# A change to a kernel

A Trainium2 kernel in raw Bass. Each change is traced through the code before it is run; then its result is given, and at the end why.

## The inputs

From the reference program:

~~~python
kernel_name = 'mk_conv_preact_d1_conv_nchw256_r2_d849b3'
_drawn_inputs = setup_inputs
def setup_inputs(seed: int=0):
    np.random.seed(seed)
    _w = jnp.asarray
    def _rec_inputs():
        import jax
        import jax.numpy as jnp
        _gk = jax.random.key(seed)
        x = -0.0002091 + 1 * jax.random.normal(jax.random.fold_in(_gk, 1), (32, 128, 56, 56), jnp.float32)
        return x
    x = _rec_inputs()
    def _L0_conv_setup():
        import jax, jax.numpy as jnp
        import numpy as np
        THRESHOLD = 0.05
        def _quantize(weight, Wp, Wn):
            max_val = jnp.max(jnp.abs(weight))
            safe_max = jnp.where(max_val > 0, max_val, jnp.ones_like(max_val))
            w_norm = jnp.where(max_val > 0, weight / safe_max, weight)
            delta = THRESHOLD * jnp.max(jnp.abs(w_norm))
            tern = jnp.where(w_norm > delta, 1.0, jnp.where(w_norm < -delta, -1.0, 0.0)).astype(weight.dtype)
            wq = jnp.where(tern > 0, Wp[0] * tern, jnp.where(tern < 0, Wn[0] * tern, tern))
            return wq
        key = jax.random.key(seed)
        k1, k2, k3 = jax.random.split(key, 3)
        x = jax.random.normal(k1, (32, 128, 56, 56), dtype=jnp.float32)
        weight = jax.random.normal(k2, (128, 128, 3, 3), dtype=jnp.float32) * 0.05
        bias = jax.random.normal(k3, (128,), dtype=jnp.float32) * 0.01
        Wp = jnp.ones((1,), dtype=jnp.float32)
        Wn = jnp.ones((1,), dtype=jnp.float32)
        return {'x': x, 'weight': weight, 'bias': bias, 'Wp': Wp, 'Wn': Wn}
    _L0_conv_all = _L0_conv_setup()
    _L0_conv_in = {k: v for k, v in _L0_conv_all.items() if k in ('weight', 'bias', 'Wp', 'Wn')}
    del _L0_conv_all
    return {'x': x, 'L0_conv_weight': _L0_conv_in['weight'], 'L0_conv_bias': _L0_conv_in['bias'], 'L0_conv_Wp': _L0_conv_in['Wp'], 'L0_conv_Wn': _L0_conv_in['Wn']}
def setup_inputs(seed=0):
    import zlib
    import numpy as np
    out = dict(_drawn_inputs(seed))
    spreads = {}
    factors = {'L0_conv_bias': 174.019}
    for name, (base, spread) in spreads.items():
        noise = np.random.default_rng([zlib.crc32(name.encode()), seed]).standard_normal(out[name].shape)
        drawn = base * np.exp(spread * noise) if base else spread * noise
        out[name] = jnp.asarray(drawn.astype(out[name].dtype))
    for name, factor in factors.items():
        out[name] = (out[name] * factor).astype(out[name].dtype)
    return out
~~~

## The kernel

This version passes the check below. Parts that the changes do not touch are left out, as marked.

~~~python
from contextlib import ExitStack
import concourse.bass as bass
from concourse import mybir
P = 128
GROUPS = 32
EPS = 1e-5
THRESHOLD = 0.05
NORM_SCALE = 256.0
X_BUFS = 4
HALVES = 2
C, D, A, B = range(4)
EVEN, ODD = range(2)
BANKS = 4
VAR_COL, MEAN_COL = 510, 511
HI, LO = range(2)
PSUM_BANK = 512
WARM_UP = 6
TURNS = (0.5, -0.5, -1.0)
ALU = mybir.AluOpType
ACT = mybir.ActivationFunctionType
F16 = mybir.dt.float16
F32 = mybir.dt.float32
I32 = mybir.dt.int32
AX_X = mybir.AxisListType.X
def conv_preact_kernel(nc, x, weight, bias, wp, wn, out):
    N_IMG, CH, H, W = x.shape
    TAPS = 3
    PAIRS = W // 2
    ROWS = H // HALVES
    COLS = ROWS * PAIRS
    BANK_ROWS = H // BANKS
    BANK_COLS = BANK_ROWS * PAIRS
    FIRST_ROWS = ROWS + 1
    GROUP_N = CH // GROUPS * H * W
    assert CH == P and weight.shape == (P, P, TAPS, TAPS) and H % HALVES == 0 and W % 2 == 0
    assert N_IMG % X_BUFS == 0 and N_IMG >= 2 * X_BUFS
    assert H % BANKS == 0 and BANKS % HALVES == 0 and BANK_COLS <= VAR_COL and TAPS * P <= PSUM_BANK
    x_dram = x.rearrange("n c h w -> n c (h w)")
    out_dram = out.rearrange("n c h w -> n c (h w)")
    with ExitStack() as ctx:
        def sb(name, shape, dt=F32):
            return ctx.enter_context(nc.sbuf_tensor(name, shape, dt))
        def sem(name):
            return ctx.enter_context(nc.semaphore(name))
# ... lines 45 to 49 left out
        d_sb = sb("d_sb", [P, BANKS, BANK_ROWS, PAIRS])
        y_sb = [sb(f"y{b}", [P, H, W]) for b in range(X_BUFS)]
        junk = sb("junk", [P, H * W], F16)
        w_raw = y_sb[1][:].rearrange("p h w -> p (h w)")[:, 0:P * TAPS * TAPS]
        w_pos = sb("w_pos", [P, P, TAPS, TAPS], F16)
        w_neg = sb("w_neg", [P, P, TAPS, TAPS], F16)
        w_lhsT = sb("w_lhsT", [P, 4, TAPS, P], F16)
        turn = sb("turn", [P, len(TURNS), P], F16)
        ident = sb("ident", [P, P])
        group_mean = sb("group_mean", [P, P])
        w_absmax = sb("w_absmax", [P, 1])
        w_max = sb("w_max", [P, 1])
        above = sb("above", [P, 1])
        below = sb("below", [P, 1])
        bias_sb = sb("bias_sb", [P, 1])
        wp_sb = sb("wp_sb", [P, 1])
        wn_sb = sb("wn_sb", [P, 1])
        equal = sb("equal", [P, 1])
        differ = sb("differ", [1, 1], I32)
        no_bias = sb("no_bias", [P, 1])
        root_of_zero = sb("root_of_zero", [P, 1])
        out_scale = sb("out_scale", [P, 2, 2])
        sums = sb("sums", [P, X_BUFS, 2])
        first_sum = sb("first_sum", [P, 1])
        negmean = sb("negmean", [P, X_BUFS])
        neg2mean = sb("neg2mean", [P, X_BUFS])
        neg_var = sb("neg_var", [P, X_BUFS])
        std = sb("std", [P, X_BUFS])
        rstd0 = sb("rstd0", [P, X_BUFS])
        newton = sb("newton", [P, X_BUFS])
        norm_scale = sb("norm_scale", [P, X_BUFS])
        even_ps = ctx.enter_context(nc.psum_tensor("even_rows", [P, BANKS * PSUM_BANK], F32))
        odd_ps = ctx.enter_context(nc.psum_tensor("odd_rows", [P, BANKS * PSUM_BANK], F32))
        STATS_BANK = (BANKS - 1) * PSUM_BANK
        var_ps = odd_ps[:, STATS_BANK + VAR_COL:STATS_BANK + VAR_COL + 1]
        stats_ps = odd_ps[:, STATS_BANK + VAR_COL:STATS_BANK + MEAN_COL + 1]
        mean_ps = odd_ps[:, STATS_BANK + MEAN_COL:STATS_BANK + MEAN_COL + 1]
        def product_ps(odd, b0=0, b1=BANKS):
            banks = (odd_ps if odd else even_ps)[:].rearrange("p (b c) -> p b c", c=PSUM_BANK)
            return banks[:, b0:b1, 0:BANK_COLS].rearrange("p b (r w) -> p b r w", w=PAIRS)
        x_loaded = [sem(f"x_loaded{b}") for b in range(X_BUFS)]
# ... lines 91 to 105 left out
        scale_ready = sem("scale_ready")
        zero_ready = sem("zero_ready")
        w_ternary = sem("w_ternary")
        w_turned = sem("w_turned")
# ... lines 110 to 113 left out
        sumsq_ready = sem("sumsq_ready")
        var_summed = sem("var_summed")
        var_ready = sem("var_ready")
        std_ready = sem("std_ready")
        rstd_ready = sem("rstd_ready")
        newton_ready = sem("newton_ready")
# ... lines 120 to 135 left out
        def wait(eng, s, value):
            if not (isinstance(value, int) and value <= 0):
                eng.wait_ge(s, value)
        class Image:
            def __init__(self, q, j):
                self.buf = j % X_BUFS
                self.turn = q + j // X_BUFS
                self.pair = j % 2
                self.q, self.j = q, j
            def count(self, per=1, plus=0):
                return self.q * (per * X_BUFS) + (self.j * per + plus)
            def half(self, h, per=1, plus=0):
                return self.count(HALVES * per, h * per + plus)
        def slots(p, eng, emit, ahead=3):
            q0 = p * N_IMG // X_BUFS
            def edge_slot(k):
                emit(*[Image(q0, k + d) if 0 <= k + d < N_IMG else None for d in range(-1, ahead)])
            for k in range(-1, X_BUFS):
                edge_slot(k)
            with eng.Fori(q0, q0 + N_IMG // X_BUFS - 2) as q:
                for j in range(X_BUFS, 2 * X_BUFS):
                    emit(*[Image(q, j + d) for d in range(-1, ahead)])
            for k in range(N_IMG - X_BUFS, N_IMG + 1):
                edge_slot(k)
        w_max_ps = odd_ps[:, PSUM_BANK:PSUM_BANK + P]
        def turned_ps(j):
            ps, bank = {C: (even_ps, 0), D: (even_ps, 1), A: (odd_ps, 2), B: (odd_ps, 3)}[j]
            return ps[:, bank * PSUM_BANK:bank * PSUM_BANK + TAPS * P]
        def plane_of(img, j):
            return other_c if j == C and img.pair else plane[j]
        def sum_of(img):
            k = (img.buf - 1) % X_BUFS
            return sums[:, k, 1:2]
        def b_slice(img):
            return slice(img.buf, img.buf + 1)
        def part(img, j, which):
            return parts[:, img.pair, j, which]
        def first_rows(t, h):
            return t[:, h * FIRST_ROWS:FIRST_ROWS + h * (H - FIRST_ROWS), :]
        def columns(t, odd):
            return t[:].rearrange("p h (w o) -> p h w o", o=2)[:, :, :, odd]
        def columns_of(t, b0, b1, odd):
            return t[:].rearrange("p (b r) (w o) -> p b r w o", b=BANKS, o=2)[:, b0:b1, :, :, odd]
        block = ctx.enter_context(nc.Block())
        @block.sync
        def _(sp):
            def run(p):
                def half_of(t, h):
                    return t[:, ROWS * h:ROWS * (h + 1), :].rearrange("p h w -> p (h w)")
                def in_dram(t, img, h):
                    return t[img.count(plus=-p * N_IMG)][:, h * 2 * COLS:(h + 1) * 2 * COLS]
                def residuals(img, h):
                    by_vector = img.buf == X_BUFS - 1 or h == 1 and img.buf == X_BUFS - 2
                    return (img.turn + 1) * 16 - 16 * p * by_vector
                def load(img, h, first=False):
                    loaded = half_x_loaded if first and h == 0 else x_loaded[img.buf]
                    sp.dma_start(half_of(x_sb[img.buf], h), in_dram(x_dram, img, h)).then_inc(loaded, 16)
                def x_free(img):
                    for of in plane_ready + [edges_ready, sumsq_ready]:
                        sp.wait_ge(of, img.count(plus=1 - X_BUFS))
                def store(img, h, by_vector=False):
                    if by_vector:
                        sp.wait_ge(half_residual_added, 1)
                    else:
                        sp.wait_ge(residual_added[img.buf][h], residuals(img, h))
                    sp.dma_start(in_dram(out_dram, img, h), half_of(y_sb[img.buf], h)).then_inc(y_stored[img.buf][h], 16)
                def store_last(img):
                    for of in first_rows_done:
                        sp.wait_ge(of, p + 1)
                    sp.dma_start(in_dram(out_dram, img, 0), half_of(y_sb[img.buf], 0)).then_inc(y_stored[img.buf][0], 16)
                    y = y_sb[img.buf][:].rearrange("p h w -> p (h w)")
                    to = out_dram[img.count(plus=-p * N_IMG)]
                    cut = 2 * COLS + 2 * BANK_COLS
                    for of in last_rows_done:
                        sp.wait_ge(of, p + 1)
                    sp.dma_start(to[:, 2 * COLS:cut], y[:, 2 * COLS:cut]).then_inc(y_stored[img.buf][1], 16)
                    sp.wait_ge(even_done, img.count(plus=1))
                    sp.wait_ge(odd_done, img.count(plus=1))
                    sp.dma_start(to[:, cut:], y[:, cut:]).then_inc(last_rows_stored, 16)
                def load_last_output(img):
                    for of in plane_ready + [edges_ready, sumsq_ready]:
                        sp.wait_ge(of, img.count(plus=1))
                    for h in range(HALVES):
                        sp.dma_start(half_of(x_sb[img.buf], h), in_dram(out_dram, img, h)).then_inc(last_output_loaded, 16)
                def emit(prev, now, nxt, far, third, fourth):
                    if nxt and not now:
                        for img in (nxt, far, third, fourth):
                            if img.buf != nxt.buf or img is nxt:
                                if p == 0 and img is far:
                                    sp.wait_ge(w_loaded, 16)
                                load(img, 0, first=img is nxt)
                                load(img, 1, first=img is nxt)
                    if now and fourth:
                        x_free(fourth)
                        load(fourth, 0)
                        load(fourth, 1)
                    if prev and now:
                        store(prev, 0)
                        store(prev, 1, by_vector=p == 0 and not nxt)
                    elif prev:
                        store_last(prev)
                    if p and now and nxt and not far:
                        load_last_output(nxt)
                slots(p, sp, emit, ahead=5)
            def all_stored(p):
                for b in range(X_BUFS):
                    for h in range(HALVES):
                        sp.wait_ge(y_stored[b][h], (p + 1) * N_IMG // X_BUFS * 16)
                sp.wait_ge(last_rows_stored, 16 * (p + 1))
# ... lines 245 to 252 left out
        def _(pool):
# ... lines 254 to 264 left out
            nc.gpsimd.affine_select(out=g, in_=g, compare_op=ALU.is_ge, fill=0.0, base=per - 1,
                                    pattern=[[per, GROUPS], [0, per]], channel_multiplier=-1).then_inc(consts_ready, 1)
            for i, by in enumerate(TURNS):
                nc.gpsimd.affine_select(out=turn[:, i], in_=turn[:, i], compare_op=ALU.not_equal, fill=by, base=0,
                                        pattern=[[-1, P]], channel_multiplier=1).then_inc(consts_ready, 1)
            def run(p):
                def difference_b(img, h):
                    rows = slice(h * ROWS, (h + 1) * ROWS)
                    even = columns(x_sb[img.buf], EVEN)
                    ins = nc.gpsimd.tensor_tensor(plane[B][:, rows, 0:PAIRS - 1], even[:, rows, 0:PAIRS - 1],
                                                  even[:, rows, 1:], ALU.subtract)
                    if h:
                        ins.then_inc(plane_ready[B], 1)
                def first_half_b(img, now):
                    pool.wait_ge(x_loaded[img.buf], img.turn * 32 + 32)
                    wait(pool, lo_ready[B], img.count())
                    if now:
                        wait(pool, product_done[A], now.half(1, 1, 1))
                        if now.j:
                            pool.wait_ge(lo_ready[C], img.count(plus=1))
                    else:
                        pool.wait_ge(var_ready, img.count(plus=1))
                    difference_b(img, 0)
                def second_half_b(img, prev):
                    if prev:
                        wait(pool, product_done[B], prev.half(1, 1, 1))
                        pool.wait_ge(lo_ready[D], img.count(plus=1))
                    else:
                        pool.wait_ge(plane_ready[A], img.count(plus=1))
                    difference_b(img, 1)
                def add_residual(img, h):
                    written = img.count(plus=1)
                    if not isinstance(written, int):
                        written = pool.to_reg(written)
                    pool.wait_ge(consts_ready, 2 + len(TURNS))
                    pool.wait_ge(even_done, written)
                    pool.wait_ge(odd_done, written)
                    y = y_sb[img.buf][:, ROWS * h:ROWS * (h + 1), :].rearrange("p h w -> p (h w)")
                    of = (out_dram if p else x_dram)[img.count(plus=-p * N_IMG)][:, h * 2 * COLS:(h + 1) * 2 * COLS]
                    pool.dma_start(y, of, accum_op=ALU.add).then_inc(residual_added[img.buf][h], 16)
                def emit(prev, now, nxt, far):
                    if now:
                        second_half_b(now, prev)
                    if prev and now:
                        add_residual(prev, 0)
                        if nxt or p:
                            add_residual(prev, 1)
                    if nxt:
                        first_half_b(nxt, now)
                slots(p, pool, emit)
            run(0)
            pool.wait_ge(flag_ready, 1)
            with pool.If(pool.value_load(differ[0:1, 0:1], min_val=0, max_val=1) != 0):
                run(1)
        @block.scalar
        def _(act):
            act.dma_start(w_raw, weight.rearrange("o i h w -> o (i h w)")).then_inc(w_loaded, 16)
            act.dma_start(wp_sb[:], wp.rearrange("(a b) -> a b", a=1).broadcast_to([P, 1])).then_inc(scalars_loaded, 16)
            act.dma_start(wn_sb[:], wn.rearrange("(a b) -> a b", a=1).broadcast_to([P, 1])).then_inc(scalars_loaded, 16)
            act.dma_start(bias_sb[:], bias.rearrange("(c a) -> c a", a=1)).then_inc(bias_loaded, 16)
            act.wait_ge(zero_ready, 1)
            nc.scalar.activation(root_of_zero[:], no_bias[:], ACT.Sqrt)
            def run(p):
                def copy_c(img):
                    if p == 0:
                        act.wait_ge(scale_ready, 1)
                        act.wait_ge(bias_loaded, 16)
                    act.wait_ge(product_done[C], img.half(HALVES - 1, 1, 1))
                    wait(act, odd_done, img.count())
                    nc.scalar.activation(c_sb[:], product_ps(EVEN), ACT.Identity, bias=(no_bias if p else bias_sb)[:, 0:1],
                                         scale=out_scale[:, p, 0:1]).then_inc(c_ready, 1)
                def copy_d(img):
                    act.wait_ge(product_done[D], img.half(HALVES - 1, 1, 1))
                    wait(act, even_done, img.count())
                    nc.scalar.activation(d_sb[:], product_ps(ODD), ACT.Identity, bias=(no_bias if p else bias_sb)[:, 0:1],
                                         scale=out_scale[:, p, 1:2]).then_inc(d_ready, 1)
                def make_hi(img, j):
                    act.wait_ge(scale_of_x_ready, img.count(plus=1))
                    act.wait_ge(plane_ready[j], img.count(plus=1))
                    if j in (A, B):
                        act.wait_ge(edges_ready, img.count(plus=1))
                    wait(act, product_done[j], img.count(HALVES, -HALVES))
                    nc.scalar.activation(part(img, j, HI), plane_of(img, j)[:], ACT.Copy,
                                         scale=norm_scale[:, b_slice(img)]).then_inc(hi_ready[j], 1)
                def centre(img):
                    act.wait_ge(sum_ready, img.count(plus=1))
                    act.wait_ge(negmean_ready, img.count(plus=1))
                    c = plane_of(img, C)
                    nc.scalar.activation(c[:], c[:], ACT.Identity,
                                         bias=neg2mean[:, b_slice(img)]).then_inc(plane_ready[C], 1)
                def make_first_hi(img):
                    act.wait_ge(scale_of_x_ready, img.count(plus=1))
                    act.wait_ge(plane_ready[C], img.count(plus=1))
                    wait(act, product_done[C], img.count(HALVES, -HALVES))
                    for h, ready in ((0, half_hi_ready), (1, hi_ready[C])):
                        nc.scalar.activation(first_rows(part(img, C, HI), h), first_rows(plane_of(img, C), h), ACT.Copy,
                                             scale=norm_scale[:, b_slice(img)]).then_inc(ready, 1)
                def take_mean(img):
                    if img.j in (0, 2, 3):
                        act.wait_ge(mean_summed, 3 * p + max(img.j, 1))
                    else:
                        act.wait_ge(var_summed, img.count())
                    b = b_slice(img)
                    nc.scalar.activation(neg2mean[:, b], mean_ps, ACT.Copy, scale=2.0)
                    nc.scalar.activation(negmean[:, b], mean_ps, ACT.Copy).then_inc(negmean_ready, 1)
                def edges(img):
                    act.wait_ge(negmean_ready, img.count(plus=1))
                    for j in (A, B):
                        wait(act, lo_ready[j], img.count())
                    xs, bias = x_sb[img.buf], negmean[:, b_slice(img)]
                    nc.scalar.activation(plane[A][:, :, 0], xs[:, :, 1], ACT.Identity, bias=bias)
                    nc.scalar.activation(plane[B][:, :, PAIRS - 1], xs[:, :, W - 2], ACT.Identity,
                                         bias=bias).then_inc(edges_ready, 1)
                def sum_squares(img):
                    act.wait_ge(negmean_ready, img.count(plus=1))
                    nc.scalar.activation(junk[:], x_sb[img.buf][:].rearrange("p h w -> p (h w)"), ACT.Square,
                                         bias=negmean[:, b_slice(img)],
                                         accum_out=sums[:, img.buf, 0:1]).then_inc(sumsq_ready, 1)
                def root(img):
                    act.wait_ge(var_ready, img.count(plus=1))
                    nc.scalar.activation(std[:, b_slice(img)], neg_var[:, b_slice(img)], ACT.Sqrt,
                                         scale=-1.0).then_inc(std_ready, 1)
                def emit(prev, now, nxt, far):
                    first_slot, second_slot = not now and not prev, now and not prev
                    third_slot = prev and prev.j == 0
                    if first_slot:
                        take_mean(nxt)
                        sum_squares(nxt)
                        centre(nxt)
                        root(nxt)
                        take_mean(far)
                        edges(nxt)
                        make_first_hi(nxt)
                        make_hi(nxt, D)
                    elif second_slot:
                        sum_squares(nxt)
                        make_hi(now, A)
                        copy_c(now)
                        root(nxt)
                        make_hi(now, B)
                        copy_d(now)
                        centre(nxt)
                        make_hi(nxt, C)
                        make_hi(nxt, D)
                        edges(nxt)
                    elif third_slot:
                        take_mean(nxt)
                        sum_squares(nxt)
                        copy_c(now)
                        make_hi(now, A)
                        root(nxt)
                        make_hi(now, B)
                        copy_d(now)
                        centre(nxt)
                        make_hi(nxt, C)
                        take_mean(far)
                        centre(far)
                        make_hi(nxt, D)
                        edges(nxt)
                        make_hi(nxt, A)
                        sum_squares(far)
                    elif now:
                        make_hi(now, B)
                        copy_c(now)
                        if nxt:
                            root(nxt)
                        if far:
                            take_mean(far)
                            centre(far)
                        if nxt:
                            make_hi(nxt, C)
                        copy_d(now)
                        if nxt:
                            make_hi(nxt, D)
                            edges(nxt)
                            make_hi(nxt, A)
                        if far:
                            sum_squares(far)
                slots(p, act, emit)
            run(0)
            act.wait_ge(flag_ready, 1)
            with act.If(act.value_load(differ[0:1, 0:1], min_val=0, max_val=1) != 0):
                for h in range(HALVES):
                    act.wait_ge(y_stored[1][h], N_IMG // X_BUFS * 16)
                act.dma_start(w_raw, weight.rearrange("o i h w -> o (i h w)")).then_inc(w_loaded, 16)
                run(1)
        @block.vector
        def _(dve):
            nc.vector.memset(no_bias[:], 0.0).then_inc(zero_ready, 1)
            steps = [0]
            def step(ins):
                steps[0] += 1
                ins.then_inc(w_step, 1)
                dve.wait_ge(w_step, steps[0])
            pos = w_pos[:].rearrange("p c h w -> p (c h w)")
            neg = w_neg[:].rearrange("p c h w -> p (c h w)")
            def local_max():
                dve.wait_ge(w_loaded, 16)
                nc.vector.tensor_reduce(w_absmax[:], w_raw, AX_X, ALU.max,
                                        apply_absolute_value=True).then_inc(w_max_local, 1)
            def ternary_weights():
                dve.wait_ge(w_max_turned, 1)
                step(nc.vector.tensor_reduce(w_max[:], w_max_ps, AX_X, ALU.max))
                nc.vector.tensor_scalar(above[:], w_max[:], THRESHOLD, None, ALU.mult)
                nc.vector.tensor_scalar(below[:], w_max[:], -THRESHOLD, None, ALU.mult).then_inc(w_step, 1)
                steps[0] += 1
                dve.wait_ge(scalars_loaded, 32)
                step(nc.vector.tensor_tensor(equal[:], wp_sb[:], wn_sb[:], ALU.is_equal))
                step(nc.vector.tensor_scalar(neg, w_raw, below[:], equal[:], ALU.is_lt, ALU.mult))
                nc.vector.scalar_tensor_tensor(pos, w_raw, above[:], neg, ALU.is_gt, ALU.subtract).then_inc(w_ternary, 1)
            def negative_weights():
                dve.wait_ge(w_loaded, 32)
                dve.wait_ge(w_ternary, 1)
                nc.vector.tensor_scalar(neg, w_raw, below[:], None, ALU.is_lt).then_inc(w_ternary, 1)
            def output_scales():
                nc.vector.tensor_tensor(differ[:], wp_sb[0:1, :], wn_sb[0:1, :], ALU.not_equal).then_inc(flag_ready, 1)
                nc.vector.tensor_scalar(out_scale[:, 0, 0:1], wp_sb[:], 1.0 / NORM_SCALE, None, ALU.mult)
                nc.vector.tensor_scalar(out_scale[:, 0, 1:2], wp_sb[:], -1.0 / NORM_SCALE, None, ALU.mult)
                nc.vector.tensor_scalar(out_scale[:, 1, 0:1], wn_sb[:], -1.0 / NORM_SCALE, None, ALU.mult)
                nc.vector.tensor_scalar(out_scale[:, 1, 1:2], wn_sb[:], 1.0 / NORM_SCALE, None, ALU.mult).then_inc(scale_ready, 1)
            def run(p):
                def turned_weights(js):
                    for j in js:
                        wait(dve, product_done[j], p * N_IMG * HALVES)
                        dve.wait_ge(w_turned, 4 * p + j + 1)
                        nc.vector.tensor_copy(w_lhsT[:, j].rearrange("p k c -> p (k c)"), turned_ps(j)).then_inc(w_ready, 1)
                def plane_free(img, j):
                    dve.wait_ge(x_loaded[img.buf], img.turn * 32 + 32)
                    wait(dve, lo_ready[j], img.count())
                def make_c(img):
                    dve.wait_ge(x_loaded[img.buf], img.turn * 32 + 32)
                    wait(dve, lo_ready[C], img.count(plus=-1))
                    xs = x_sb[img.buf]
                    nc.vector.scalar_tensor_tensor(plane_of(img, C)[:], columns(xs, EVEN), 1.0, columns(xs, ODD), ALU.mult, ALU.add,
                                                   accum_out=sum_of(img)).then_inc(sum_ready, 1)
                def make_first_c(img, h):
# ... lines 501 to 506 left out
                    ins = nc.vector.scalar_tensor_tensor(plane_of(img, C)[:, rows], columns(xs, EVEN)[:, rows], 1.0, columns(xs, ODD)[:, rows],
                                                         ALU.mult, ALU.add,
                                                         accum_out=sum_of(img) if h else first_sum[:])
                    if h == 0:
                        ins.then_inc(x_loaded[img.buf], 16)
                    else:
                        ins.then_inc(sum_ready, 1)
                def make_first_d(img, h):
                    plane_free(img, D)
                    rows = slice(h * ROWS, (h + 1) * ROWS)
                    ins = nc.vector.tensor_tensor(plane[D][:, rows], columns(x_sb[img.buf], ODD)[:, rows],
                                                  columns(x_sb[img.buf], EVEN)[:, rows], ALU.subtract)
                    if h:
                        ins.then_inc(plane_ready[D], 1)
                def make_d(img):
                    plane_free(img, D)
                    xs = x_sb[img.buf]
                    nc.vector.tensor_tensor(plane[D][:], columns(xs, ODD), columns(xs, EVEN),
                                            ALU.subtract).then_inc(plane_ready[D], 1)
                def make_a(img):
                    plane_free(img, A)
                    odd = columns(x_sb[img.buf], ODD)
                    nc.vector.tensor_tensor(plane[A][:, :, 1:], odd[:, :, 1:], odd[:, :, 0:PAIRS - 1],
                                            ALU.subtract).then_inc(plane_ready[A], 1)
                def variance(img):
                    dve.wait_ge(var_summed, img.count(plus=1))
                    by = (NORM_SCALE / 2) ** -2
                    nc.vector.tensor_scalar(neg_var[:, b_slice(img)], var_ps, by, -EPS * by,
                                            ALU.mult, ALU.add).then_inc(var_ready, 1)
                def first_rstd(img):
                    b = b_slice(img)
                    dve.wait_ge(std_ready, img.count(plus=1))
                    nc.vector.reciprocal(rstd0[:, b], std[:, b]).then_inc(rstd_ready, 1)
                def newton_factor(img):
                    b = b_slice(img)
                    dve.wait_ge(rstd_ready, img.count(plus=1))
                    nc.vector.tensor_scalar(newton[:, b], rstd0[:, b], rstd0[:, b], neg_var[:, b],
                                            ALU.mult, ALU.mult).then_inc(newton_ready, 1)
                def scale_of_x(img):
                    b = b_slice(img)
                    dve.wait_ge(newton_ready, img.count(plus=1))
                    nc.vector.tensor_scalar(norm_scale[:, b], newton[:, b], 3.0, rstd0[:, b],
                                            ALU.add, ALU.mult).then_inc(scale_of_x_ready, 1)
                def rstd_of_x(img):
                    first_rstd(img)
                    newton_factor(img)
                    scale_of_x(img)
                def make_lo(img, j):
                    dve.wait_ge(hi_ready[j], img.count(plus=1))
                    nc.vector.scalar_tensor_tensor(part(img, j, LO), plane_of(img, j)[:], norm_scale[:, b_slice(img)],
                                                   part(img, j, HI), ALU.mult, ALU.subtract).then_inc(lo_ready[j], 1)
                def make_first_lo(img):
                    for h, hi, lo in ((0, half_hi_ready, half_lo_ready), (1, hi_ready[C], lo_ready[C])):
                        dve.wait_ge(hi, p + 1 if h == 0 else img.count(plus=1))
                        nc.vector.scalar_tensor_tensor(first_rows(part(img, C, LO), h), first_rows(plane_of(img, C), h),
                                                       norm_scale[:, b_slice(img)], first_rows(part(img, C, HI), h),
                                                       ALU.mult, ALU.subtract).then_inc(lo, 1)
                def output_rows(img, odd):
                    prod, other, ready, done = ((A, d_sb, d_ready, even_done), (B, c_sb, c_ready, odd_done))[odd]
                    dve.wait_ge(product_done[prod], img.half(HALVES - 1, 1, 1))
                    dve.wait_ge(ready, img.count(plus=1))
                    for h in range(HALVES):
                        wait(dve, y_stored[img.buf][h], img.turn * 16)
                    nc.vector.scalar_tensor_tensor(columns_of(y_sb[img.buf], 0, BANKS, odd), product_ps(odd),
                                                   out_scale[:, p, 0:1], other[:], ALU.mult, ALU.add).then_inc(done, 1)
                def add_half_residual(img):
                    dve.wait_ge(x_loaded[img.buf], img.turn * 32 + 32)
                    dve.wait_ge(even_done, img.count(plus=1))
                    dve.wait_ge(odd_done, img.count(plus=1))
                    y, x = [t[img.buf][:, ROWS:2 * ROWS, :] for t in (y_sb, x_sb)]
                    nc.vector.tensor_tensor(y, y, x, ALU.add).then_inc(half_residual_added, 1)
                def add_last_residual(img, h, odd):
                    if p:
                        dve.wait_ge(last_output_loaded, 32)
                    t, ready = ((d_sb, d_ready), (c_sb, c_ready))[odd]
                    dve.wait_ge(ready, img.count(plus=1))
                    b = slice(2 * h, 2 * h + 2)
                    nc.vector.tensor_tensor(t[:, b], t[:, b], columns_of(x_sb[img.buf], 2 * h, 2 * h + 2, odd), ALU.add).then_inc(last_residual, 1)
                def last_output_rows(img, b0, b1, odd, done):
                    prod, other = ((A, d_sb), (B, c_sb))[odd]
                    if b1 % 2:
                        dve.wait_ge(last_bank_done[odd], p + 1)
                    else:
                        dve.wait_ge(product_done[prod], img.half(b1 // 2 - 1, 1, 1))
                    dve.wait_ge(last_residual, 4 * p + 2 * (b0 // 2) + odd + 1)
                    wait(dve, y_stored[img.buf][b0 // 2], img.turn * 16)
                    nc.vector.scalar_tensor_tensor(columns_of(y_sb[img.buf], b0, b1, odd), product_ps(odd, b0, b1), out_scale[:, p, 0:1], other[:, b0:b1],
                                                   ALU.mult, ALU.add).then_inc(done, 1)
                def emit(prev, now, nxt, far):
                    first_slot, second_slot = not now and not prev, now and not prev
                    third_slot = prev and prev.j == 0
                    if first_slot:
                        if p == 0:
                            local_max()
                        make_first_c(nxt, 0)
                        make_first_c(nxt, 1)
                        if p == 0:
                            ternary_weights()
                        make_c(far)
                        make_first_d(nxt, 0)
                        variance(nxt)
                        turned_weights((C, D))
                        rstd_of_x(nxt)
                        make_first_d(nxt, 1)
                        make_first_lo(nxt)
                    elif second_slot:
                        make_lo(now, D)
                        make_a(now)
                        turned_weights((A, B))
                        if p == 0:
                            output_scales()
                        variance(nxt)
                        make_lo(now, A)
                        make_d(nxt)
                        rstd_of_x(nxt)
                        make_lo(now, B)
                        output_rows(now, EVEN)
                        make_lo(nxt, C)
                        make_c(far)
                        make_lo(nxt, D)
                    elif now and nxt:
                        output_rows(prev, ODD)
                        if third_slot:
                            make_a(now)
                        if far:
                            make_c(far)
                        if third_slot:
                            variance(nxt)
                        make_lo(now, A)
                        if not third_slot:
                            variance(nxt)
                        make_d(nxt)
                        rstd_of_x(nxt)
                        make_lo(now, B)
                        make_a(nxt)
                        make_lo(nxt, C)
                        output_rows(now, EVEN)
                        make_lo(nxt, D)
                    elif now:
                        output_rows(prev, ODD)
                        make_lo(now, A)
                        make_lo(now, B)
                        if p == 0:
                            add_half_residual(prev)
                        for odd in (EVEN, ODD):
                            add_last_residual(now, 0, odd)
                        last_output_rows(now, 0, 2, EVEN, first_rows_done[EVEN])
                        last_output_rows(now, 0, 2, ODD, first_rows_done[ODD])
                        for odd in (EVEN, ODD):
                            add_last_residual(now, 1, odd)
                        last_output_rows(now, 2, 3, EVEN, last_rows_done[EVEN])
                        last_output_rows(now, 2, 3, ODD, last_rows_done[ODD])
                        last_output_rows(now, 3, 4, EVEN, even_done)
                        last_output_rows(now, 3, 4, ODD, odd_done)
                slots(p, dve, emit)
# ... lines 662 to 666 left out
        def _(pe):
            def run(p):
                def turn_max():
                    pe.wait_ge(w_max_local, 1)
                    nc.tensor.transpose(w_max_ps, w_absmax[:].broadcast_to([P, P]), ident[:]).then_inc(w_max_turned, 1)
                def turn_weights(of):
                    pe.wait_ge(w_ternary, p + 1)
                    taps = {C: ((0, 0), (1, 0), (2, 0)), D: ((0, 1), (1, 0), (2, 1)), A: ((0, 2),), B: ((2, 2),)}
                    for j in of:
                        for kh in range(TAPS):
                            for n, (kw, t) in enumerate(taps[j]):
                                ins = nc.tensor.matmul(turned_ps(j)[:, kh * P:(kh + 1) * P],
                                                       (w_neg if p else w_pos)[:, :, kh, kw], turn[:, t],
                                                       start=n == 0, stop=n == len(taps[j]) - 1)
                        ins.then_inc(w_turned, 1)
                def warm_up():
                    for _ in range(WARM_UP):
                        nc.tensor.matmul(odd_ps[:, 0:TAPS * P], turn[:, 0],
                                         turn[:].rearrange("p k c -> p (k c)"), start=True, stop=True)
                def sum_first_mean(img):
                    pe.wait_ge(sum_ready, img.count(plus=1))
                    nc.tensor.matmul(mean_ps, group_mean[:], first_sum[:], start=True, stop=False)
                    nc.tensor.matmul(mean_ps, group_mean[:], sum_of(img), start=False,
                                     stop=True).then_inc(mean_summed, 1)
                def sum_mean(img, start):
                    pe.wait_ge(sum_ready, img.count(plus=1))
                    nc.tensor.matmul(mean_ps, group_mean[:], sum_of(img), start=start, stop=True,
                                     skip_group_check=not start).then_inc(mean_summed, 1)
                def sum_stats(img, ahead):
                    pe.wait_ge(sumsq_ready, img.count(plus=1))
                    if ahead:
                        pe.wait_ge(sum_ready, ahead.count(plus=1))
                        nc.tensor.matmul(stats_ps, group_mean[:], sums[:, img.buf, :], start=True,
                                         stop=True).then_inc(var_summed, 1)
                    else:
                        nc.tensor.matmul(var_ps, group_mean[:], sums[:, img.buf, 0:1], start=True,
                                         stop=True).then_inc(var_summed, 1)
                def sum_var(img, start):
                    pe.wait_ge(sumsq_ready, img.count(plus=1))
                    nc.tensor.matmul(var_ps, group_mean[:], sums[:, img.buf, 0:1], start=start, stop=True,
                                     skip_group_check=not start).then_inc(var_summed, 1)
                def multiply(img, prod, b, done=None):
                    odd = prod in (D, B)
                    for kh, which in ((1, HI), (0, HI), (0, LO), (2, HI), (2, LO), (1, LO)):
                        r0 = max(b * BANK_ROWS, 1 - kh)
                        r1 = min((b + 1) * BANK_ROWS, H + 1 - kh)
                        ins = nc.tensor.matmul(product_ps(odd, b, b + 1)[:, 0, r0 - b * BANK_ROWS:r1 - b * BANK_ROWS, :],
                                               w_lhsT[:, prod, kh, :], part(img, prod, which)[:, r0 + kh - 1:r1 + kh - 1, :],
                                               start=(kh, which) == (1, HI) and prod in (C, D), stop=(kh, which) == (1, LO),
                                               skip_group_check=prod in (A, B))
                    if b % 2:
                        ins.then_inc(product_done[prod], 1)
                    elif done:
                        ins.then_inc(done, 1)
                def emit(prev, now, nxt, far):
                    first_slot, second_slot = not now and not prev, now and not prev
                    third_slot = prev and prev.j == 0
                    if first_slot:
                        wait(pe, odd_done, nxt.count())
                        wait(pe, even_done, nxt.count())
                        if p == 0:
                            turn_max()
                        sum_first_mean(nxt)
                        pe.wait_ge(negmean_ready, nxt.count(plus=1))
                        turn_weights((C, D))
                        sum_stats(nxt, far)
                        pe.wait_ge(var_ready, nxt.count(plus=1))
                        pe.wait_ge(negmean_ready, far.count(plus=1))
                        turn_weights((A, B))
                        warm_up()
                    if second_slot:
                        pe.wait_ge(w_ready, 4 * p + 2)
                    if now:
                        if second_slot:
                            pe.wait_ge(half_lo_ready, p + 1)
                        else:
                            pe.wait_ge(lo_ready[C], now.count(plus=1))
                        wait(pe, even_done, now.count())
                        multiply(now, C, 0)
                        multiply(now, C, 1)
                        if second_slot:
                            pe.wait_ge(lo_ready[C], now.count(plus=1))
                        multiply(now, C, 2)
                        multiply(now, C, 3)
                        wait(pe, odd_done, now.count())
                        if third_slot:
                            sum_mean(nxt, start=True)
                        pe.wait_ge(lo_ready[D], now.count(plus=1))
                        multiply(now, D, 0)
                        if nxt and not second_slot and not third_slot:
                            sum_stats(nxt, far)
                        multiply(now, D, 1)
                        if second_slot:
                            pe.wait_ge(w_ready, 4 * p + 4)
                        multiply(now, D, 2)
                        if second_slot:
                            sum_var(nxt, start=True)
                        if third_slot:
                            pe.wait_ge(negmean_ready, nxt.count(plus=1))
                            sum_var(nxt, start=False)
                        if nxt:
                            pe.wait_ge(var_ready, nxt.count(plus=1))
                        if far and not second_slot and not third_slot:
                            pe.wait_ge(negmean_ready, far.count(plus=1))
                        multiply(now, D, 3)
                        pe.wait_ge(lo_ready[A], now.count(plus=1))
                        pe.wait_ge(c_ready, now.count(plus=1))
                        multiply(now, A, 0)
                        multiply(now, A, 1)
                        if nxt:
                            multiply(now, A, 2)
                            multiply(now, A, 3)
                        pe.wait_ge(lo_ready[B], now.count(plus=1))
                        pe.wait_ge(d_ready, now.count(plus=1))
                        if third_slot:
                            sum_mean(far, start=False)
                        multiply(now, B, 0)
                        multiply(now, B, 1)
                        if not nxt:
                            multiply(now, A, 2, done=last_bank_done[EVEN])
                        multiply(now, B, 2, done=None if nxt else last_bank_done[ODD])
                        if not nxt:
                            multiply(now, A, 3)
                        if third_slot:
                            pe.wait_ge(negmean_ready, far.count(plus=1))
                        multiply(now, B, 3)
                slots(p, pe, emit)
# ... lines 794 to 798 left out
_INS = ['x', 'L0_conv_weight', 'L0_conv_bias', 'L0_conv_Wp', 'L0_conv_Wn']
def kernel(**inputs):
# ... lines 801 to 806 left out
    for name in _INS:
        a = _np.ascontiguousarray(inputs[name])
        arrays[f"in_{name}_dram"] = a
        args.append(nc.dram_tensor(f"in_{name}_dram", a.shape, _mybir.dt.from_np(a.dtype), kind="ExternalInput").ap())
    shape = inputs['x'].shape
    args.append(nc.dram_tensor("out_0_dram", shape, _mybir.dt.float32, kind="ExternalOutput").ap())
# ... lines 813 to 816 left out
~~~

## The check

Each version is built for the chip and then run in the instruction-level simulator with its race detector on. The run must end, and the outputs must be finite and agree with the reference within bounds. A version can fail by a data race, a semaphore race, a deadlock, NaN or inf, wrong values, a read of memory that it has not written, or a refusal by the build. The simulator fills memory that was never written with NaN and refuses most reads of bytes that still belong to an earlier tile.

## Change 1, to the kernel above

~~~diff
--- before.py
+++ after.py
@@ -6,6 +6,7 @@
 EPS = 1e-5
 THRESHOLD = 0.05
 NORM_SCALE = 256.0
+VAR_SCALE = (NORM_SCALE / 2) ** -2
 X_BUFS = 4
 HALVES = 2
 C, D, A, B = range(4)
@@ -67,6 +68,7 @@
         equal = sb("equal", [P, 1])
         differ = sb("differ", [1, 1], I32)
         no_bias = sb("no_bias", [P, 1])
+        eps_sb = sb("eps_sb", [P, 1])
         root_of_zero = sb("root_of_zero", [P, 1])
         out_scale = sb("out_scale", [P, 2, 2])
         sums = sb("sums", [P, X_BUFS, 2])
@@ -322,7 +324,7 @@
             act.dma_start(wp_sb[:], wp.rearrange("(a b) -> a b", a=1).broadcast_to([P, 1])).then_inc(scalars_loaded, 16)
             act.dma_start(wn_sb[:], wn.rearrange("(a b) -> a b", a=1).broadcast_to([P, 1])).then_inc(scalars_loaded, 16)
             act.dma_start(bias_sb[:], bias.rearrange("(c a) -> c a", a=1)).then_inc(bias_loaded, 16)
-            act.wait_ge(zero_ready, 1)
+            act.wait_ge(zero_ready, 2)
             nc.scalar.activation(root_of_zero[:], no_bias[:], ACT.Sqrt)
             def run(p):
                 def copy_c(img):
@@ -381,9 +383,9 @@
                                          bias=negmean[:, b_slice(img)],
                                          accum_out=sums[:, img.buf, 0:1]).then_inc(sumsq_ready, 1)
                 def root(img):
-                    act.wait_ge(var_ready, img.count(plus=1))
-                    nc.scalar.activation(std[:, b_slice(img)], neg_var[:, b_slice(img)], ACT.Sqrt,
-                                         scale=-1.0).then_inc(std_ready, 1)
+                    act.wait_ge(var_summed, img.count(plus=1))
+                    nc.scalar.activation(std[:, b_slice(img)], var_ps, ACT.Sqrt, bias=eps_sb[:],
+                                         scale=-VAR_SCALE).then_inc(std_ready, 1)
                 def emit(prev, now, nxt, far):
                     first_slot, second_slot = not now and not prev, now and not prev
                     third_slot = prev and prev.j == 0
@@ -425,16 +427,16 @@
                         sum_squares(far)
                     elif now:
                         make_hi(now, B)
-                        copy_c(now)
+                        if nxt and prev.j != 1:
+                            centre(nxt)
                         if nxt:
                             root(nxt)
                         if far:
                             take_mean(far)
-                            centre(far)
+                        copy_c(now)
+                        copy_d(now)
                         if nxt:
                             make_hi(nxt, C)
-                        copy_d(now)
-                        if nxt:
                             make_hi(nxt, D)
                             edges(nxt)
                             make_hi(nxt, A)
@@ -450,6 +452,7 @@
                 run(1)
         @block.vector
         def _(dve):
+            nc.vector.memset(eps_sb[:], EPS * VAR_SCALE).then_inc(zero_ready, 1)
             nc.vector.memset(no_bias[:], 0.0).then_inc(zero_ready, 1)
             steps = [0]
             def step(ins):
@@ -530,8 +533,7 @@
                                             ALU.subtract).then_inc(plane_ready[A], 1)
                 def variance(img):
                     dve.wait_ge(var_summed, img.count(plus=1))
-                    by = (NORM_SCALE / 2) ** -2
-                    nc.vector.tensor_scalar(neg_var[:, b_slice(img)], var_ps, by, -EPS * by,
+                    nc.vector.tensor_scalar(neg_var[:, b_slice(img)], var_ps, VAR_SCALE, -EPS * VAR_SCALE,
                                             ALU.mult, ALU.add).then_inc(var_ready, 1)
                 def first_rstd(img):
                     b = b_slice(img)
@@ -635,9 +637,11 @@
                         make_lo(now, A)
                         if not third_slot:
                             variance(nxt)
+                        first_rstd(nxt)
                         make_d(nxt)
-                        rstd_of_x(nxt)
+                        newton_factor(nxt)
                         make_lo(now, B)
+                        scale_of_x(nxt)
                         make_a(nxt)
                         make_lo(nxt, C)
                         output_rows(now, EVEN)
@@ -766,6 +770,7 @@
                             sum_var(nxt, start=False)
                         if nxt:
                             pe.wait_ge(var_ready, nxt.count(plus=1))
+                            pe.wait_ge(std_ready, nxt.count(plus=1))
                         if far and not second_slot and not third_slot:
                             pe.wait_ge(negmean_ready, far.count(plus=1))
                         multiply(now, D, 3)
~~~

### Trace

1. Diff, in order.
 - Constant `VAR_SCALE` = 128^-2.
 - New `eps_sb` [P,1] F32.
 - The scalar wait on `zero_ready` goes from 1 to 2.
 - `root` waits `var_summed` instead of `var_ready`, and reads `var_ps` (odd bank 3, column 510) instead of `neg_var`, with bias `eps_sb` and scale `-VAR_SCALE`.
 - Steady scalar slot: `centre(nxt)` if `prev.j != 1` replaces `centre(far)`; `copy_c` and `copy_d` now stand together after `take_mean(far)`.
 - Vector: a memset of `eps_sb` increments `zero_ready`; `variance` uses the constant; the shared slot splits `rstd_of_x` into three calls.
 - PE: extra wait on `std_ready` before `multiply(now, D, 3)`.

2. Constant and arithmetic. The old input was `neg_var = var_ps*by - EPS*by`, and the root took scale -1. The new one is `-VAR_SCALE*var_ps + EPS*VAR_SCALE`, the same number up to rounding. `neg_var` keeps its value for the Newton step. An activation may read PSUM, and `eps_sb` is an F32 [P,1] bias.

3. Space. With W=56, x and y take 100352 B. If the hidden planes and parts have the shapes their uses imply, parts take 50176, five planes 31360, c/d/junk 18816 and the weights 4608+4608-4608+3072. Counted separately, w_pos is 2304 and w_neg 2304, so weights are 7680 with `w_lhsT`. `turn`, `ident` and `group_mean` add 768+512+512. The sum is 210176 B, and the small tensors add a few hundred. Against about 212,800 B, about 1.9 KB remains even if each small tensor is padded to 32 B. The new tensor adds 4 B, or 32 B padded. The x_sb, plane and part declarations are left out, so this total rests on their uses.

4. `zero_ready`. Two vector memsets each add 1, first `eps_sb`, then `no_bias`. The scalar engine waits for 2 before any root, so `eps_sb` is written before its first read. No other wait on this semaphore is printed; some blocks are left out.

5. Who is centred? First slot: 0. Second slot (now=0): 1. Third slot (now=1): 2 and 3. At now=2, `prev.j` is 1 and image 3 is skipped, since it is already done. At now=3, `prev.j`=2, so image 4 is centred. In the loop `j` runs 4 to 7, so `prev.j` is 3 to 6 and never 1; each trip centres nxt, 5 onwards. In the closing edge slots `prev.j` is at least 27; now=30 centres 31, and now=31 has no nxt. Every image is centred exactly once, so `plane_ready[C]` keeps its count.

6. Could the later centre work on overwritten data? At now=3, `make_c(far)` writes image 5's plane while image 4's is centred. `plane_of` alternates by `pair`, so the buffers differ. `make_c` waits `lo_ready[C]` for image 3, past the last use of that odd plane. `neg2mean` of image 4 was taken in the slot before, in its own column, and `centre` waits `negmean_ready`.

7. Loads. `x_free(fourth)` at now=3 has fourth=7 and waits `plane_ready[C]` >= 4, meaning images 0 to 3. Image 3 was centred in the third slot. In the loop, image now was centred in the previous slot. `load_last_output(31)` at now=30, in the second pass only, waits `plane_ready[C]` >= 64, which slot 30 supplies before anything that needs the load.

8. Deadlock in a steady slot, now=5. Scalar: hi(5,B), centre 6, root 6, mean 7, copy_c 5, copy_d 5, hi(6,C). PE: C banks, D0, `sum_stats(6,7)`, D1, D2, then waits on `var_ready`, `std_ready` and `negmean_ready`, then D3. The root needs `var_summed` 7, which precedes that wait. hi(5,B) needs pool's second half, whose conditions are product B of image 4 and `lo_ready[D]` of 5, both from the past slot. Vector: output_rows(4,ODD), make_c 7, lo(5,A), variance 6, reciprocal 6. None needs PE's D3. `copy_d` needs D3, which of the scalar engine's work in this slot needs only roots and means issued before `copy_d`. `copy_c` comes later than before, but PE needs `c_ready` only at A, after D3. hi(6,C) now follows `copy_d`, and vector asks for it only after scale. No ring forms.

9. Third slot, now=1. Vector now stops at `first_rstd(2)` before `make_d(2)`. Scalar reaches root 2 after sum_squares 2, copy_c 1 and hi(1,A). Those need `sumsq`/mean inputs, C products, `odd_done` 1 and `make_a(1)`, and vector gives its share of these before `variance`. PE's `sum_var(2)` follows D2. Second slot: root 1 needs `sum_var(1)` after D2, and D2 needs `w_ready` 4, given by `turned_weights((A, B))` before variance. In the first slot `sum_stats(0, 1)` needs sumsq 0 and `make_c(1)`, both earlier than the root and variance.

10. Does PE overwrite `var_ps` under the new scalar read? In slots with a now, `pe.wait_ge(std_ready, nxt.count(plus=1))` stands before D3, the next write of bank 3. The first slot has no such wait, but `turn_weights((A, B))`, which writes odd bank 3, follows `negmean_ready` for far. That increment comes from a scalar instruction behind root 0. The Trainium skill's PSUM page states that the ScalarE queue is strict FIFO, so the root has read by then.

11. Newton inputs. `std_ready` no longer implies `var_ready`. `newton_factor` reads `neg_var`, written by the vector engine, after waiting for `rstd_ready` from the later reciprocal. That op stands between them on the FIFO engine and its completion is waited for. The same use covers `above`, which has no increment of its own and is covered by the step on `below`. The vector-engine page's stale-read warning is met by both the wait and the intervening op.

12. Column reuse. `std` column b is rewritten four images later. Meanwhile the scalar engine has waited for `scale_of_x_ready` of the earlier image, which lies behind its reciprocal.

13. Do `root` and `variance` clash? Both wake on `var_summed` and read column 510 of bank 3, scalar and vector at once. `take_mean(far)` can also overlap `variance`, which the old `var_ready` wait prevented. Both sides only read, and the bytes are settled, so values stand and no ordinary read/write race exists. The PSUM page warns that two engines on one bank and quadrant collide on silicon, reads against reads included. That is a real exposure on the device; it fails the check only if the race detector models read/read bank conflicts, which the printed material does not settle.

14. Forecast. Sums, counts, order and slots close. The riskiest access is the scalar read of `var_ps`: against PE it is closed by the `std_ready` wait before D3 and by `negmean_ready` in the first slot. The remaining risk is the read/read bank overlap of step 13. A pass is the likelier result, with B as the alternative.

Verdict before the run: it passes the check (chance of passing: 76 in 100).

### Result

The version failed with a data race.

~~~text
PsumBankConflict: PSUM bank conflict (core 0): Activation READ(odd_rows) and the earlier DVE READ(odd_rows) both use PSUM bank 7, partitions 0-31, and nothing orders them: the earlier instruction is DVE instruction #14 and engine Activation is only synchronized with DVE instructions through #12.
Prior Instruction I-2179 : DVE TensorScalarPtr wait:S[var_summed]>=1 out=[dt.float32@neg_var_set:[[4, 128], [1, 1]]] in=[dt.float32@odd_rows_set+2046:[[2048, 128], [1, 1]], 0.00006103515625, -0.0000000006103515625] op0=AluOpType.mult reverse0=False op1=AluOpType.add reverse1=False apply_transpose=False is_tensor_scalar_addr=False is_scalar_tensor_tensor=False is_tensor_tensor_scan=False negate_second_output=False  update:S[var_ready]++1
Current Instruction I-1122 : ACT Activation wait:S[var_summed]>=1 out=[dt.float32@std_set:[[4, 128], [1, 1]]] in=[dt.float32@odd_rows_set+2046:[[2048, 128], [1, 1]], dt.float32@eps_sb_set:[[1, 128], [1, 1]], -0.00006103515625, 0] func=ActivationFunctionType.Sqrt  update:S[std_ready]++1
~~~

## Trying a fix

Step 13 found this overlap. Activation I-1122 in `root` and DVE I-2179 in `variance` both wait only on `var_summed` before reading `odd_rows` in bank 7; Activation knows DVE through #12, not #14. `root` must wait for `var_ready`, which also shields `take_mean(far)`.

~~~diff
--- before.py
+++ after.py
@@ -384,5 +384,5 @@
                                          accum_out=sums[:, img.buf, 0:1]).then_inc(sumsq_ready, 1)
                 def root(img):
-                    act.wait_ge(var_summed, img.count(plus=1))
+                    act.wait_ge(var_ready, img.count(plus=1))
                     nc.scalar.activation(std[:, b_slice(img)], var_ps, ACT.Sqrt, bias=eps_sb[:],
                                          scale=-VAR_SCALE).then_inc(std_ready, 1)
~~~

`var_ready` puts the vector read before both the root and the following `take_mean(far)`, and it still implies the PE sum. PE keeps its `std_ready` wait before D3, so the bank stays readable. `variance` needs nothing from the root of the same image, so no ring arises. No count or space changes. The main remaining risk is a fault hidden behind this one in the moved centring or copies, whose waits recount cleanly. Chance of passing: 90 in 100.

The patched version passed the check.

The pass confirms that the `var_ready` wait orders the two reads; this version was not run on a chip. It cures the fault: each image's Sqrt follows the vector read of the same column. It gives up the part of the change that let `root` start on `var_summed`, and with it the overlap with `variance`. The direct read of `var_ps`, the moved centring and the split Newton calls stay. No other printed place in the patched version shows the same slip.

## Why change 1 failed

The rule comes from the message and from the Trainium skill's PSUM page: two engines on one bank × quadrant collide, reads against reads included, and colliding readers mostly get wrong data. Before the change, `root` took `neg_var` from SBUF, behind `variance`. On a chip the failing version is exposed whenever the two short reads overlap; how often they do was not measured.

The trace in hindsight. Step 13 found the exact pair and cited the PSUM page, then let it go: "it fails the check only if the race detector models read/read bank conflicts, which the printed material does not settle". The check's text fails a version for a data race without saying whether two reads of one bank count, but the page counts reads against reads as collisions. An unordered pair of that kind deserved more weight than the trace gave it. The step's inference from "Both sides only read" to "values stand" is false on a chip, where colliding readers can get wrong data although the stored bytes are settled. Step 14 instead called a pass "the likelier result". It named the right access, the scalar read of `var_ps`: against PE that read is closed, while against `variance` nothing closes it.

Step 13's second suspicion is sound in the code: the old `act.wait_ge(var_ready, ...)` in `root` also kept the later `take_mean(far)` behind `variance`. The message does not name that pair. The patched version orders it again, since `take_mean(far)` follows `root` on the scalar engine.

The PE ordering in step 10 and the space sum in step 3 hold on recount, the latter as far as the left-out declarations match their uses.

To carry over. When a change makes a second engine read PSUM directly in place of an SBUF copy, look for a wait between the two engines' accesses to that bank and quadrant even if both only read; a shared wait on the producer does not order them. Also check which later reads the removed wait had been holding back.
